# Layer 1 PSUM layout: placement of the accumulator, the edge-term tile and the attention coefficients, with the copies and waits around them

A Trainium2 kernel in raw Bass, reviewed for correctness before it was run.

## The reference

~~~python
import numpy as np
import jax
import jax.numpy as jnp
def _softmax(x, axis=-1):
    return jax.nn.softmax(x, axis=axis)
def _gelu(x):
    return jax.nn.gelu(x, approximate=True)
def _silu(x):
    return jax.nn.silu(x)
def _sigmoid(x):
    return jax.nn.sigmoid(x)
def _layernorm(x, axis=-1, eps=1e-05):
    m = jnp.mean(x, axis=axis, keepdims=True)
    v = jnp.var(x, axis=axis, keepdims=True)
    return (x - m) / jnp.sqrt(v + eps)
def _scatter_add(tgt, idx, src, axis=0):
    return tgt.at[idx].add(src)
def _segment_sum(src, seg, n):
    return jax.ops.segment_sum(src, seg, n)
kernel_name = 'mk_gnn_preln_d4_gnn_r8_87cd6f'
def setup_inputs(seed: int=0):
    np.random.seed(seed)
    _w = jnp.asarray
    def _rec_inputs():
        import jax
        import jax.numpy as jnp
        _gk = jax.random.key(seed)
        x = -0.0005121 + 1.001 * jax.random.normal(jax.random.fold_in(_gk, 1), (12500, 32), jnp.float32)
        src = jax.random.randint(jax.random.fold_in(_gk, 2), (200000,), 0, 12500, jnp.int32)
        dst = jnp.minimum((12500 * jax.random.uniform(jax.random.fold_in(_gk, 3), (200000,)) ** 2.0).astype(jnp.int32), 99999)
        _o = jnp.argsort(dst, stable=True)
        src = src[_o]
        dst = dst[_o]
        edge_attr_32 = -9.77346e-05 + 0.999888 * jax.random.normal(jax.random.fold_in(_gk, 12), (200000, 32), jnp.float32)
        edge_type_86 = jax.random.randint(jax.random.fold_in(_gk, 14), (200000,), 0, 86, jnp.int32)
        edge_weight = jax.random.uniform(jax.random.fold_in(_gk, 15), (200000,), jnp.float32, 0.0, 0.999999)
        return (x, src, dst, edge_attr_32, edge_type_86, edge_weight)
    x, src, dst, edge_attr_32, edge_type_86, edge_weight = _rec_inputs()
    def _L0_gnn_setup():
        import jax, jax.numpy as jnp
        import numpy as np
        N_NODES = 12500
        N_EDGES = 200000
        D = 32
        key = jax.random.key(seed)
        k1, k2, k3, k4, k5 = jax.random.split(key, 5)
        node_inputs = jax.random.normal(k1, (N_NODES, D), dtype=jnp.float32)
        edge_inputs = jax.random.normal(k2, (N_EDGES, D), dtype=jnp.float32)
        src = jax.random.randint(k3, (N_EDGES,), 0, N_NODES, dtype=jnp.int32)
        dst = jax.random.randint(k4, (N_EDGES,), 0, N_NODES, dtype=jnp.int32)
        lim = 1.0 / np.sqrt(D)
        W = jax.random.uniform(k5, (D, D), minval=-lim, maxval=lim, dtype=jnp.float32)
        b = jnp.zeros((D,), dtype=jnp.float32)
        eps = jnp.zeros((1,), dtype=jnp.float32)
        return {'node_inputs': node_inputs, 'edge_inputs': edge_inputs, 'src': src, 'dst': dst, 'W': W, 'b': b, 'eps': eps}
    _L0_gnn_all = _L0_gnn_setup()
    _L0_gnn_in = {k: v for k, v in _L0_gnn_all.items() if k in ('W', 'b', 'eps')}
    del _L0_gnn_all
    def _L1_gnn_setup():
        import jax, jax.numpy as jnp
        import numpy as np
        N_NODES = 6250
        N_EDGES = 100000
        INP_DIM = 32
        OUT_DIM = 32
        ATTN_DIM = 32
        NUM_RELS = 86
        NUM_BASES = 16
        GAMMA = 0.0
        key = jax.random.key(seed)
        ks = jax.random.split(key, 12)
        return {'h': jax.random.normal(ks[0], (N_NODES, INP_DIM), jnp.float32), 'weight': jax.random.normal(ks[1], (NUM_BASES, INP_DIM, OUT_DIM), jnp.float32), 'w_comp': jax.random.normal(ks[2], (NUM_RELS, NUM_BASES), jnp.float32), 'self_loop_weight': jax.random.normal(ks[3], (INP_DIM, OUT_DIM), jnp.float32), 'A1_w': jax.random.normal(ks[4], (ATTN_DIM, INP_DIM), jnp.float32), 'A1_b': jax.random.normal(ks[5], (ATTN_DIM,), jnp.float32), 'A2_w': jax.random.normal(ks[6], (ATTN_DIM, INP_DIM), jnp.float32), 'A2_b': jax.random.normal(ks[7], (ATTN_DIM,), jnp.float32), 'rel_emb': jax.random.normal(ks[8], (NUM_RELS, ATTN_DIM), jnp.float32), 'src': jax.random.randint(ks[9], (N_EDGES,), 0, N_NODES, jnp.int32), 'dst': jax.random.randint(ks[10], (N_EDGES,), 0, N_NODES, jnp.int32), 'etype': jax.random.randint(ks[11], (N_EDGES,), 0, NUM_RELS, jnp.int32)}
    _L1_gnn_all = _L1_gnn_setup()
    _L1_gnn_in = {k: v for k, v in _L1_gnn_all.items() if k in ('weight', 'w_comp', 'self_loop_weight', 'A1_w', 'A1_b', 'A2_w', 'A2_b', 'rel_emb')}
    del _L1_gnn_all
    def _L2_gnn_setup():
        import jax, jax.numpy as jnp
        import numpy as np
        N = 6250
        E = 200000
        F_IN = 32
        F_OUT = 32
        key = jax.random.key(seed)
        k_x, k_ei, k_norm, k_w, k_b = jax.random.split(key, 5)
        x = jax.random.normal(k_x, (N, F_IN), dtype=jnp.float32)
        edge_index = jax.random.randint(k_ei, (2, E), 0, N, dtype=jnp.int64)
        norm = jax.random.uniform(k_norm, (E,), dtype=jnp.float32)
        W = jax.random.normal(k_w, (F_IN, F_OUT), dtype=jnp.float32) / np.sqrt(F_IN)
        b = jax.random.normal(k_b, (F_OUT,), dtype=jnp.float32) * 0.01
        return {'x': x, 'edge_index': edge_index, 'norm': norm, 'W': W, 'b': b}
    _L2_gnn_all = _L2_gnn_setup()
    _L2_gnn_in = {k: v for k, v in _L2_gnn_all.items() if k in ('W', 'b')}
    del _L2_gnn_all
    def _L3_gnn_setup():
        import jax, jax.numpy as jnp
        import numpy as np
        N_NODES = 12500
        N_EDGES = 200000
        IN_FEAT = 32
        OUT_FEAT = 32
        key = jax.random.key(seed)
        k1, k2, k3, k4 = jax.random.split(key, 4)
        feat = jnp.ones((N_NODES, IN_FEAT), dtype=jnp.float32)
        src = jax.random.randint(k1, (N_EDGES,), 0, N_NODES, dtype=jnp.int64)
        dst = jax.random.randint(k2, (N_EDGES,), 0, N_NODES, dtype=jnp.int64)
        W = jax.random.normal(k3, (OUT_FEAT, IN_FEAT), dtype=jnp.float32) * 0.05
        b = jax.random.normal(k4, (OUT_FEAT,), dtype=jnp.float32) * 0.05
        return {'feat': feat, 'src': src, 'dst': dst, 'W': W, 'b': b}
    _L3_gnn_all = _L3_gnn_setup()
    _L3_gnn_in = {k: v for k, v in _L3_gnn_all.items() if k in ('W', 'b')}
    del _L3_gnn_all
    return {'x': x, 'src': src, 'dst': dst, 'edge_attr_32': edge_attr_32, 'edge_type_86': edge_type_86, 'edge_weight': edge_weight, 'L0_gnn_W': _L0_gnn_in['W'], 'L0_gnn_b': _L0_gnn_in['b'], 'L0_gnn_eps': _L0_gnn_in['eps'], 'L1_gnn_weight': _L1_gnn_in['weight'], 'L1_gnn_w_comp': _L1_gnn_in['w_comp'], 'L1_gnn_self_loop_weight': _L1_gnn_in['self_loop_weight'], 'L1_gnn_A1_w': _L1_gnn_in['A1_w'], 'L1_gnn_A1_b': _L1_gnn_in['A1_b'], 'L1_gnn_A2_w': _L1_gnn_in['A2_w'], 'L1_gnn_A2_b': _L1_gnn_in['A2_b'], 'L1_gnn_rel_emb': _L1_gnn_in['rel_emb'], 'L2_gnn_W': _L2_gnn_in['W'], 'L2_gnn_b': _L2_gnn_in['b'], 'L3_gnn_W': _L3_gnn_in['W'], 'L3_gnn_b': _L3_gnn_in['b']}
def reference(x, src, dst, edge_attr_32, edge_type_86, edge_weight, L0_gnn_W, L0_gnn_b, L0_gnn_eps, L1_gnn_weight, L1_gnn_w_comp, L1_gnn_self_loop_weight, L1_gnn_A1_w, L1_gnn_A1_b, L1_gnn_A2_w, L1_gnn_A2_b, L1_gnn_rel_emb, L2_gnn_W, L2_gnn_b, L3_gnn_W, L3_gnn_b):
    import jax
    import jax.numpy as jnp
    def _L0_gnn_ref(node_inputs, edge_inputs, src, dst, W, b, eps):
        import jax, jax.numpy as jnp
        import numpy as np
        N_NODES = 12500
        N_EDGES = 200000
        D = 32
        msg = jax.nn.relu(node_inputs[src] + edge_inputs)
        agg = jax.ops.segment_sum(msg, dst, num_segments=N_NODES)
        h = (1.0 + eps[0]) * node_inputs + agg
        return h @ W.T + b
    def _L1_gnn_ref(h, weight, w_comp, self_loop_weight, A1_w, A1_b, A2_w, A2_b, rel_emb, src, dst, etype):
        import jax, jax.numpy as jnp
        import numpy as np
        N_NODES = 6250
        N_EDGES = 100000
        INP_DIM = 32
        OUT_DIM = 32
        ATTN_DIM = 32
        NUM_RELS = 86
        NUM_BASES = 16
        GAMMA = 0.0
        E = src.shape[0]
        N = h.shape[0]
        x = h[src]
        y = h[dst]
        c = w_comp[etype]
        xb = jnp.einsum('ei,bio->ebo', x, weight)
        msg = jnp.einsum('eb,ebo->eo', c, xb)
        x_hat = x @ A1_w.T + A1_b
        y_hat = y @ A2_w.T + A2_b + rel_emb[etype]
        scale = jnp.sqrt(jnp.asarray(INP_DIM, h.dtype))
        a = jnp.tanh(jax.nn.relu(jnp.sum(x_hat * y_hat, axis=-1) / scale))
        a = jnp.where(a > GAMMA, a, jnp.zeros_like(a))
        nei = jax.ops.segment_sum(a[:, None] * msg, dst, num_segments=N)
        last_e = jax.ops.segment_max(jnp.arange(E, dtype=jnp.int32), dst, num_segments=N)
        last_e = jnp.clip(last_e, 0, E - 1)
        curr = h[src[last_e]] @ self_loop_weight
        in_deg = jax.ops.segment_sum(jnp.ones((E,), h.dtype), dst, num_segments=N)
        h_new = jnp.where((in_deg > 0)[:, None], nei + curr, jnp.zeros_like(nei))
        return jax.nn.relu(h_new)
    def _L2_gnn_ref(x, edge_index, norm, W, b):
        import jax, jax.numpy as jnp
        import numpy as np
        N = 6250
        E = 200000
        F_IN = 32
        F_OUT = 32
        x_j = x[edge_index[0]]
        msg = norm[:, None] * x_j
        agg = jax.ops.segment_sum(msg, edge_index[1], num_segments=x.shape[0])
        return jax.nn.relu(agg @ W + b)
    def _L3_gnn_ref(feat, src, dst, W, b):
        import jax, jax.numpy as jnp
        import numpy as np
        N_NODES = 12500
        N_EDGES = 200000
        IN_FEAT = 32
        OUT_FEAT = 32
        msgs = feat[src]
        h_N = jax.ops.segment_sum(msgs, dst, num_segments=feat.shape[0])
        return jnp.einsum('nf,of->no', h_N, W) + b
    edge_index = jnp.stack([src, dst])
    h = jnp.maximum(_layernorm(x, axis=-1), 0.0)
    x = x + _L0_gnn_ref(h, edge_attr_32, src, dst, L0_gnn_W, L0_gnn_b, L0_gnn_eps)
    h = jnp.maximum(_layernorm(x, axis=-1), 0.0)
    x = x + _L1_gnn_ref(h, L1_gnn_weight, L1_gnn_w_comp, L1_gnn_self_loop_weight, L1_gnn_A1_w, L1_gnn_A1_b, L1_gnn_A2_w, L1_gnn_A2_b, L1_gnn_rel_emb, src, dst, edge_type_86)
    h = jnp.maximum(_layernorm(x, axis=-1), 0.0)
    x = x + _L2_gnn_ref(h, edge_index, edge_weight, L2_gnn_W, L2_gnn_b)
    h = jnp.maximum(_layernorm(x, axis=-1), 0.0)
    x = x + _L3_gnn_ref(h, src, dst, L3_gnn_W, L3_gnn_b)
    return x
_drawn_inputs = setup_inputs
def setup_inputs(seed=0):
    import zlib
    import numpy as np
    out = dict(_drawn_inputs(seed))
    spreads = {'L0_gnn_b': (0.0, 0.1)}
    factors = {'edge_weight': 4.898, 'L2_gnn_b': 200.0, 'L3_gnn_b': 56.022}
    for name, (base, spread) in spreads.items():
        noise = np.random.default_rng([zlib.crc32(name.encode()), seed]).standard_normal(out[name].shape)
        drawn = base * np.exp(spread * noise) if base else spread * noise
        out[name] = jnp.asarray(drawn.astype(out[name].dtype))
    for name, factor in factors.items():
        out[name] = (out[name] * factor).astype(out[name].dtype)
    return out
~~~

## The kernel before

This version passed the check below.

Parts that the change does not touch are left out, as marked.

~~~python
import concourse.bass as bass
from concourse import mybir
from contextlib import ExitStack
F32 = mybir.dt.float32
I32 = mybir.dt.int32
BF16 = mybir.dt.bfloat16
ALU = mybir.AluOpType
ACT = mybir.ActivationFunctionType
AX = mybir.AxisListType
P = 128
N_NODES, N_EDGES, D = 12500, 200000, 32
RELS, BASES = 86, 16
EPS = 1e-5
BLOCKS = -(-N_NODES // P)
LAST_NODES = N_NODES - (BLOCKS - 1) * P
TILES = -(-N_EDGES // P)
ROWCH = -(-TILES // P)
FULL_CH = TILES // P
TAIL_TILES = N_EDGES // P - FULL_CH * P
HALF = N_EDGES - (N_EDGES // P) * P
WB = 8
EXN = BLOCKS - 1
EXW = -(-BLOCKS // WB) - 1
EXTRAS = EXN + EXW
LOTS, HB = 4, 4
BODY = LOTS * HB
STEPS_N = -(-(EXN + TILES) // BODY) * BODY
STEPS_W = -(-(TILES + EXW) // BODY) * BODY
FIRST = (EXN, 0, EXN, EXN)
COLS = EXN + STEPS_W
XW = EXN + TILES
LAST_LOTS = -(-((TILES + EXW - 1) % BODY + 1) // HB)
C = tuple(n // BODY for n in (STEPS_W, STEPS_N, STEPS_W, STEPS_W))
BEFORE = tuple(sum(C[:l]) for l in range(5))
MAIN = (N_EDGES // P) // BODY
TAIL = STEPS_W - MAIN * BODY
P1_LOTS = -(-BLOCKS // 4)
FAR = float(1 << 20)
FEAT = BLOCKS * D
BANK = 512
GROUPS = -(-BLOCKS // 4)
BANKS = -(-FEAT // BANK)
BLOCKS_IN = BANK // D
MSG = D * BASES
ROW1 = MSG + D
PROD = MSG + 3 * D
WINW = -(-BLOCKS // WB)
ID0, ID = WINW * WB * D, 2 * WB
ORDER = (0, 1, 2, 0, 1)
PASSES = ((0, (0, 0, 0, 1)), (1, (1, 1, 2, 2)))
AHEAD = 2
YC = BASES + D
def gnn(nc, x_in, src, dst, edge_attr, etype, weight, W0, b0, eps0, W1, wcomp, wself, A1, A1b, A2, A2b,
        relemb, W2, b2, W3, b3, out):
    tableD = [nc.dram_tensor(f"table{l}", (BLOCKS * P, ROW1 if l == 1 else D), F32, kind="Internal").ap()
              for l in range(4)]
    selfD = nc.dram_tensor("self_loop_table", (BLOCKS * P, D), F32, kind="Internal").ap()
    rowsD = nc.dram_tensor("edge_rows", (ROWCH * P, 4 * P), F32, kind="Internal").ap()
    stepsD = nc.dram_tensor("step_rows", (STEPS_N, 2 * P), BF16, kind="Internal").ap()
    windowN = nc.dram_tensor("step_window_narrow", (STEPS_N, 1), I32, kind="Internal").ap()
    windowW = nc.dram_tensor("step_window_wide", (STEPS_W, 1), I32, kind="Internal").ap()
    attrD = nc.dram_tensor("attr_tail", (TAIL * P, D), F32, kind="Internal").ap()
    ctx = ExitStack()
    with ctx:
        ctx.enter_context(nc.allow_non_contiguous_dma("small weights and window offsets"))
        def sb(name, shape, dt=F32):
            return ctx.enter_context(nc.sbuf_tensor(name, shape, dt))
        def sem(name):
            return ctx.enter_context(nc.semaphore(name))
# ... lines 70 to 80 left out
        DLOC, BLK, WGT, SRC = range(4)
# ... lines 82 to 90 left out
        RSRC, DST, RWGT, ETY = range(4)
# ... lines 92 to 114 left out
        bias1 = sb("bias1", [P, 2 * D])
        relc = sb("relc", [P, YC])
        relparts = sb("relparts", [P, 3, YC], BF16)
        relrest = sb("relrest", [P, 2, YC])
        unused = sb("unused", [1, 4, LOTS, 4])
        opeps = sb("opeps", [P, 1])
        small = sb("small", [P, 6, BLOCKS])
        arena = sb("arena", [P, 19600])
        used = [0]
        def region(n, dt=F32):
            a = arena[:, used[0]:used[0] + n]
            used[0] += n
            return a if dt == F32 else a.bitcast(dt)
        raw = region(4 * ROWCH * P, I32).rearrange("p (a c e) -> p a c e", a=4, c=ROWCH)
        rows = region(ROWCH * 4 * P).rearrange("p (c a e) -> p c a e", c=ROWCH, a=4)
        rloc = region(ROWCH * P).rearrange("p (c e) -> p c e", c=ROWCH)
        wloc = region(ROWCH * P).rearrange("p (c e) -> p c e", c=ROWCH)
        rbf = region(ROWCH * P, BF16).rearrange("p (c a e) -> p c a e", c=ROWCH, a=2)
        xrow = region(4 * P).rearrange("p (a e) -> p a e", a=4)
        xattr = arena[:, 0:P * D]
        xloc = region(P)
        xbf = region(P, BF16).rearrange("p (a e) -> p a e", a=2)
        padbf = region(P, BF16)
        tcol = region(16)
        tcoli = region(16, I32)
        firstw = region(4 * ROWCH).rearrange("p (a c) -> p a c", a=4)
        firstwi = region(4 * ROWCH, I32).rearrange("p (a c) -> p a c", a=4)
        tmpi = arena[:, P * D:P * D + 2 * COLS].bitcast(I32).rearrange("p (a s) -> p a s", a=2)
        before = tT[:, 0:ROWCH * EXTRAS].rearrange("p (c w) -> p c w", c=ROWCH)
        wnat = tT[:, ROWCH * EXTRAS:ROWCH * EXTRAS + (BASES + 1) * D].rearrange("p (b o) -> p b o", b=BASES + 1)
        tflat = t[:, :, :].rearrange("p b f -> p (b f)")
        wrest, wsplit = tflat[:, 0:PROD], tflat[:, PROD:4 * PROD].bitcast(BF16)[:, 0:3 * PROD].rearrange(
            "p (a f) -> p a f", a=3)
        used[0] = 0
        wmsg = arena[:, P * D:P * D + BODY * WB * D].rearrange("p (h u w f) -> p h u w f", h=LOTS, u=HB, w=WB)
        onehotb = arena[:, P * D + BODY * WB * D:P * D + BODY * (WB * D + P // 2)].bitcast(BF16).rearrange(
            "p (h u n) -> p h u n", h=LOTS, u=HB)
        g1 = region(LOTS * HB * ROW1).rearrange("p (h u f) -> p h u f", h=LOTS, u=HB)
        prods = [v.rearrange("p (u o b) -> p u o b", u=HB, o=D) for v in (region(HB * MSG), tT[:, 0:HB * MSG])]
        rowb = region(LOTS * HB * P, BF16).rearrange("p (h u a e) -> p h u a e", h=LOTS, u=HB, a=2)
        nodeT = region(LOTS * HB * P).rearrange("p (h u e) -> p h u e", h=LOTS, u=HB)
        relT = region(LOTS * HB * P // 2, BF16).rearrange("p (h u e) -> p h u e", h=LOTS, u=HB)
        off = region(HB * 2 * P).rearrange("p (u a e) -> p u a e", u=HB, a=2)
        yc = region(LOTS * HB * YC).rearrange("p (h u f) -> p h u f", h=LOTS, u=HB)
        yprod = region(2 * HB * D).rearrange("p (u f) -> p u f", f=D)
        coef = region(LOTS * HB * BASES).rearrange("p (h u b) -> p h u b", h=LOTS, u=HB)
        score = region(LOTS * HB)
        att = region(LOTS * HB)
        away = region(HB * P).rearrange("p (u n) -> p u n", u=HB)
        assert used[0] <= 19600, used[0]
        trow = arena[:, 0:16 * ROW1].rearrange("p (r f) -> p r f", r=16)
        hparts = arena[:, 16 * ROW1:16 * ROW1 + BLOCKS * len(ORDER) * D // 2].bitcast(BF16).rearrange(
            "p (b a f) -> p b a f", b=BLOCKS, a=len(ORDER))
        partsT = tT[:, 0:6 * BANK].bitcast(BF16).rearrange("p (r b a n) -> p r b a n", r=6, b=4, a=2)
        y = t
        ps = ctx.enter_context(nc.psum_tensor("ps", [P, 8 * BANK], F32))
        acc = ps[:, 0:FEAT]
        W7 = 7 * BANK
        mask, wmask = (ps[:, W7 + a * BODY * WB:W7 + (a + 1) * BODY * WB].rearrange("p (h u w) -> p h u w", h=LOTS, u=HB)
                       for a in range(2))
        iota_ps = ps[:, W7 + BANK - P:W7 + BANK]
        ps7 = ps[:, 7 * BANK:7 * BANK + HB * YC].rearrange("p (u f) -> p u f", u=HB)
        def parts_bank(g):
            at = (6 + g % 2) * BANK
            return ps[:, at:at + BANK].bitcast(BF16).rearrange("p (b a n) -> p b a n", b=4, a=2)
        def after(i, k, n, end):
            return None if end and k + n >= LOTS else (i + (k + n) // LOTS, (k + n) % LOTS)
        x_loaded = sem("x_loaded")
        loaded = sem("weights_loaded")
        ends_loaded = sem("edge_ends_loaded")
        kinds_loaded = sem("edge_kinds_loaded")
        rows_cast = sem("rows_cast")
        pads_set = sem("pads_set")
        consts = sem("consts_ready")
        ident_ready = sem("identity_ready")
        dve_chain = sem("dve_chain")
        wts_T = sem("weights_transposed")
# ... lines 192 to 260 left out
        def _(sp):
# ... lines 262 to 320 left out
            def put_windows(of):
                sp.dma_start(window[:, 0:of.shape[0]], of.rearrange("s a -> a s")).then_inc(window_loaded, 16)
            put_windows(windowW)
            sp.wait_ge(extra_attr, 32)
# ... lines 325 to 365 left out
        def _(pool):
# ... lines 367 to 370 left out
            pool.memset(x[:, BLOCKS - 1, :], 0.0).then_inc(pads_set, 1)
            pool.iota(iota_i[:, :], pattern=[[1, P]], base=0, channel_multiplier=0).then_inc(pads_set, 1)
            pool.iota(part_i[:, :], pattern=[[0, 1]], base=0, channel_multiplier=1).then_inc(pads_set, 1)
            pool.memset(ident[:, :], 0.0).then_inc(ident_ready, 1)
            pool.wait_ge(ident_ready, 1)
# ... lines 376 to 378 left out
            for j in range(4):
# ... lines 380 to 382 left out
                pool.dma_start(wdiag[q, 1, q], W2).then_inc(loaded, 16)
                pool.dma_start(wnat[q, 0:BASES, :], W1.rearrange("b i o -> i b o")).then_inc(loaded, 16)
                pool.dma_start(wnat[q, BASES, :], wself).then_inc(loaded, 16)
                pool.dma_start(anat[:, 0, j, :], A1).then_inc(loaded, 16)
                pool.dma_start(anat[:, 1, j, :], A2).then_inc(loaded, 16)
            pool.dma_start(bias1[:, 0:D], A1b.partition_broadcast(P)).then_inc(loaded, 16)
            pool.dma_start(bias1[:, D:], A2b.partition_broadcast(P)).then_inc(loaded, 16)
            for k, b in enumerate((b0, b2, b3)):
                pool.dma_start(biasrow[:, k, :], b.rearrange("(a f) -> a f", a=1)).then_inc(loaded, 16)
            pool.dma_start(relc[0:RELS, 0:BASES], wcomp).then_inc(loaded, 16)
            pool.dma_start(relc[0:RELS, BASES:YC], relemb).then_inc(loaded, 16)
            pool.dma_start(opeps[:, :], eps0.partition_broadcast(P)).then_inc(loaded, 16)
            pool.wait_ge(extra_ready, 1)
# ... lines 396 to 400 left out
            X = slice(0, EXW)
# ... lines 402 to 440 left out
        def _(act):
# ... lines 442 to 444 left out
            def square(l, b):
                act.wait_ge(centered, BANKS * l + b + 1)
                nc.scalar.activation(tf[:, columns(b)], hf[:, columns(b)], ACT.Square).then_inc(squared, 1)
            def norm(l, done):
                for b in range(done, BANKS):
# ... lines 450 to 453 left out
            act.wait_ge(ends_loaded, 9 * 16)
            nc.scalar.copy(rows[:, :, DST, :], raw[:, 0]).then_inc(rows_cast, 1)
            act.wait_ge(kinds_loaded, 6 * 16)
            nc.scalar.copy(rows[:, :, ETY, :], raw[:, 3]).then_inc(rows_cast, 1)
            nc.scalar.copy(rbf[:, :, 1, :], raw[:, 3]).then_inc(local_ready, 1)
            act.wait_ge(src_T, 1)
            for b in range(-(-ROWCH // 4)):
# ... lines 461 to 489 left out
            def linear(l, q):
                def sums(b):
                    nc.scalar.copy(tf[:, columns(b)], ps[:, columns(b)]).then_inc(t_ready, 1)
                if l:
                    for k in range(LOTS):
# ... lines 495 to 503 left out
                if l < 3:
                    norm(l + 1, BANKS - 3)
            def next_lot(l, i, k, end):
                if end and l != 1 and k >= LAST_LOTS:
                    act.wait_ge(idx_ready[k], BEFORE[l + 1])
                    act.wait_ge(gathered[l][k], i * 64)
                else:
                    act.wait_ge(gathered[l][k], i * 64 + 64)
                if not end:
                    lot(l, i + 1, k)
                elif l < 3:
                    lot(l + 1, 0, k)
            def lots(l):
                with act.Fori(0, C[l] - 1) as i:
                    for k in range(LOTS):
                        next_lot(l, i, k, False)
                for k in range(LOTS):
                    next_lot(l, C[l] - 1, k, True)
            act.wait_ge(tabs_ready, 2)
            lots(0)
            linear(0, 0)
            def high(b):
                w = slice(b * BLOCKS_IN, min((b + 1) * BLOCKS_IN, BLOCKS))
                act.wait_ge(h_ready, BANKS + b + 1)
                for at in (0, 3):
                    last = nc.scalar.copy(hparts[:, w, at, :], h[:, w, :])
                last.then_inc(high_ready, 1)
            def middle(b):
                w = slice(b * BLOCKS_IN, min((b + 1) * BLOCKS_IN, BLOCKS))
                act.wait_ge(rest_ready, b + 1)
                for at in (1, 4):
                    last = nc.scalar.copy(hparts[:, w, at, :], t[:, w, :])
                last.then_inc(mid_ready, 1)
            def copy_parts(g):
                n = min(4, BLOCKS - 4 * g)
                act.wait_ge(partsT_done, g + 1)
                nc.scalar.copy(partsT[:, g % 6, 0:n], parts_bank(g)[:, 0:n]).then_inc(partsT_copied, 1)
            for b in range(2):
                high(b)
# ... lines 543 to 545 left out
            for g in range(GROUPS):
                for b in range(4 * g, min(4 * g + 4, BLOCKS)):
                    act.wait_ge(p1_done, b + 1)
                    if b >= 16 and b % 4 == 0:
                        act.wait_ge(p1_out[b // 4 % LOTS], 16 * (b // 16))
                    at = (b % 3) * 2 * BANK
                    nc.scalar.copy(trow[:, b % 16, 0:MSG // 2], ps[:, at:at + MSG // 2]).then_inc(p1_copied, 1)
                if g + AHEAD < GROUPS:
                    copy_parts(g + AHEAD)
                b = g // 4 + 2
                if b < BANKS and g % 4 < 2:
                    (high, middle)[g % 4](b)
            def copy_yc(i, k):
                act.wait_ge(yc_done[k], i + 2)
                act.wait_ge(coef_ready[k // 2], i + 1)
                nc.scalar.copy(yc[:, k], ps7).then_inc(yc_copied, 1)
            def attention(i, p):
                act.wait_ge(score_ready[p], i + 1)
                w = slice(2 * p * HB, (2 * p + 2) * HB)
                nc.scalar.activation(att[:, w], score[:, w], ACT.Tanh, scale=float(D) ** -0.5).then_inc(att_ready[p], 1)
            def selector_distances(i, k):
                act.wait_ge(steps_loaded[k], i * 16 + 16)
                act.wait_ge(sel_ready[(k - 1) % LOTS], i + (1 if k == 0 else 2))
                nc.scalar.activation(off[:, :, :, :], rowb[:, k], ACT.Abs, scale=-1.0, bias=part[:, 0:1]
                                     ).then_inc(off_ready[k], 1)
            def selectors(i, k):
                act.wait_ge(off_ready[k], i + 1)
                act.wait_ge(yc_done[k], i + 1)
                nc.scalar.activation(nodeT[:, k], off[:, :, 0, :], ACT.Relu, scale=-1.0, bias=ones[:, 0:1]
                                     ).then_inc(node_sel_ready[k], 1)
                nc.scalar.activation(relT[:, k], off[:, :, 1, :], ACT.Relu, scale=-1.0, bias=ones[:, 0:1]
                                     ).then_inc(sel_ready[k], 1)
            def self_lot(i):
                nc.scalar.copy(selfidx[:, :], selfi[:, bass.ds(i, 1)]).then_inc(self_idx_ready, 1)
            def self_loop(i):
                act.wait_ge(self_gathered, i * 16 + 16)
                nc.scalar.activation(h[:, bass.ds(i, 1), :], selfrow[:, :].unsqueeze(1), ACT.Identity,
                                     scale=has_edge[:, bass.ds(i, 1)]).then_inc(self_used, 1)
                self_lot(i + 1)
            def body1(i, end):
                for k in range(LOTS):
                    ahead = [after(i, k, n, end) for n in range(5)]
                    if k == 0:
                        next_lot(1, i, 0, end)
                    if k + 1 < LOTS:
                        next_lot(1, i, k + 1, end)
                    for u in range(HB):
                        last = nc.scalar.activation(away[:, u, :], iota[:, :], ACT.Abs, scale=-1.0,
                                                    bias=tabs[:, DLOC, bass.ds(i * BODY + (k * HB + u), 1)])
                    last.then_inc(away_ready[k], 1)
                    if ahead[4]:
                        selector_distances(*ahead[4])
                    act.wait_ge(away_ready[k], i + 1)
                    act.wait_ge(mm_done[k], i + (BEFORE[1] + 1))
                    nc.scalar.activation(onehot[:, k], away[:, :, :], ACT.Relu, scale=-1.0, bias=ones[:, 0:1]
                                         ).then_inc(onehot_ready[k], 1)
                    if ahead[4]:
                        selectors(*ahead[4])
                    if k % 2 == 1 and ahead[1]:
                        attention(ahead[1][0], ahead[1][1] // 2)
                    if ahead[3]:
                        copy_yc(*ahead[3])
                    act.wait_ge(onehot_ready[k], i + 1)
            for k in range(4):
                selector_distances(0, k)
                selectors(0, k)
            for k in range(3):
                copy_yc(0, k)
            attention(0, 0)
            act.wait_ge(self_found, 1)
            self_lot(0)
            with act.Fori(0, BLOCKS) as i:
                body1(i, False)
                self_loop(i)
            with act.Fori(BLOCKS, C[1] - 1) as i:
                body1(i, False)
            body1(C[1] - 1, True)
            norm(2, 0)
            lots(2)
# ... lines 625 to 628 left out
        def _(dve):
            chain = [0]
            def step(ins):
                chain[0] += 1
                ins.then_inc(dve_chain, 1)
                dve.wait_ge(dve_chain, chain[0])
            tt, ts, cp = nc.vector.tensor_tensor, nc.vector.tensor_scalar, nc.vector.tensor_copy
            nc.vector.memset(nat[:, :, :], 0.0).then_inc(consts, 1)
            nc.vector.memset(wdiag[:, 1, :], 0.0).then_inc(consts, 1)
# ... lines 638 to 645 left out
            nc.vector.memset(tabs[:, DLOC, XW:STEPS_N], FAR)
            free = [s[k] for s in (row_used, msg_ready, mm_done, sel_ready, yc_done) for k in range(LOTS)] + coef_ready + [yc_copied]
            for n, s in enumerate(free):
                nc.vector.memset(msg[:, 0, 0, n:n + 1], 0.0).then_inc(s, 1)
            nc.vector.memset(msg[:, 0, 1, 0:1], 0.0).then_inc(self_idx_ready, BEFORE[1])
            nc.vector.memset(msg[:, 0, 1, 1:2], 0.0).then_inc(self_used, BEFORE[1] + 1)
            dve.wait_ge(pads_set, 6)
            cp(iota[:, :], iota_i[:, :])
            cp(iota_ps, iota_i[:, :])
            step(cp(part[:, :], part_i[:, :]))
            nc.vector.tensor_scalar_add(part1[:, :], part[:, :], 1.0)
# ... lines 657 to 661 left out
            def norm(l, residual):
# ... lines 663 to 667 left out
                for turn in range(BANKS + 3):
# ... lines 669 to 674 left out
                    if 0 <= b < BANKS:
                        w, wide = of(b)
                        dve.wait_ge(mean_ready, BANKS * l + b + 1)
                        stt(h[:, w, :], wide(total_), -1.0 / D, x[:, w, :], ALU.mult, ALU.add).then_inc(centered, 1)
                    b = turn - 1
                    if 0 <= b < BANKS:
# ... lines 681 to 685 left out
                step(last)
                ts(var, var, 1.0 / D, EPS, ALU.mult, ALU.add).then_inc(var_ready, 1)
                dve.wait_ge(std_ready, l + 1)
                step(nc.vector.reciprocal(r, std))
# ... lines 690 to 717 left out
            X = slice(0, EXTRAS)
# ... lines 719 to 791 left out
            W = slice(EXN, COLS)
# ... lines 793 to 816 left out
            def body0(i, lots_):
                for k in range(lots_):
                    masks(0, i, k)
                    dve.wait_ge(gathered[0][k], i * 64 + 64)
                    dve.wait_ge(attr_loaded[k], i * 16 + 16)
                    tt(total[:, k], grow[:, k], attr[:, k], ALU.add).then_inc(row_used[k], 1)
                    onehots(i, k, onehot)
                    onehots(i, k, onehotb)
# ... lines 825 to 836 left out
            def linear_residual(q, relu):
                def add(b):
                    w = columns(b)
                    dve.wait_ge(lin_done, BANKS * q + b + 1)
# ... lines 841 to 853 left out
            nc.vector.tensor_single_scalar(has_edge[:, :], selfv[:, :], 1.0, ALU.min)
            ts(selfi[:, :], selfv[:, :], -1.0, 0.0, ALU.add, ALU.max).then_inc(self_found, 1)
            for b in range(BANKS):
                w = columns(b)
# ... lines 858 to 861 left out
            def rest(b):
                w = slice(b * BLOCKS_IN, min((b + 1) * BLOCKS_IN, BLOCKS))
                dve.wait_ge(high_ready, b + 1)
                tt(r1[:, w, :], h[:, w, :], hparts[:, w, 0, :], ALU.subtract).then_inc(rest_ready, 1)
            def low(b):
                w = slice(b * BLOCKS_IN, min((b + 1) * BLOCKS_IN, BLOCKS))
                dve.wait_ge(mid_ready, b + 1)
                tt(hparts[:, w, 2, :], r1[:, w, :], hparts[:, w, 1, :], ALU.subtract).then_inc(parts_ready, 1)
            r1 = t
            for b in range(2):
                rest(b)
                low(b)
            for g in range(GROUPS):
# ... lines 875 to 886 left out
                if b < BANKS and g % 4 < 2:
                    (rest, low)[g % 4](b)
            def score_terms(i, p, first=False):
                for k in (2 * p, 2 * p + 1):
                    dve.wait_ge(gathered[1][k], i * 64 + 64)
                dve.wait_ge(yc_copied, i * LOTS + (2 * p + 3))
                if not first:
                    dve.wait_ge(score_ready[1 - p], i + p)
                tt(yprod[:, :, :], pair(p, g1)[:, :, MSG:ROW1], pair(p, yc)[:, :, BASES:YC], ALU.mult
                   ).then_inc(yprod_ready[p], 1)
            def score_sum(i, p):
# ... lines 898 to 900 left out
            def coefficients(i, p):
                dve.wait_ge(att_ready[p], i + 1)
                w = slice(2 * p * HB, (2 * p + 2) * HB)
                nc.vector.scalar_tensor_tensor(pair(p, coef), att[:, w].unsqueeze(2).to_broadcast([P, 2 * HB, BASES]),
                                               0.0, pair(p, yc)[:, :, 0:BASES], ALU.max, ALU.mult
                                               ).then_inc(coef_ready[p], 1)
            def products(i, k):
                dve.wait_ge(msg_ready[(k - 2) % LOTS], i + (BEFORE[1] + (1 if k < 2 else 2)))
                tt(prods[k % 2][:, :, :, :], g1[:, k, :, 0:MSG].rearrange("p u (o b) -> p u o b", o=D),
                   coef[:, k].unsqueeze(2).to_broadcast([P, HB, D, BASES]), ALU.mult).then_inc(row_used[k], 1)
            def messages(i, k):
                dve.wait_ge(row_used[k], i + (BEFORE[1] + 2))
                dve.wait_ge(mm_done[k], i + (BEFORE[1] + 1))
                nc.vector.reduce_sum(msg[:, k], prods[k % 2][:, :, :, :], AX.X).then_inc(msg_ready[k], 1)
            def body1(i, end):
                for k in (0, 2):
                    ahead = after(i, k, 2, end)
                    if ahead:
                        ahead = (ahead[0], ahead[1] // 2)
                    dve.wait_ge(coef_ready[k // 2], i + 2)
                    products(i, k)
                    products(i, k + 1)
                    if ahead:
                        score_terms(*ahead)
                        score_sum(*ahead)
                    messages(i, k)
                    if ahead:
                        coefficients(*ahead)
                    messages(i, k + 1)
            score_terms(0, 0, first=True)
            score_sum(0, 0)
            coefficients(0, 0)
            with dve.Fori(0, C[1] - 1) as i:
                body1(i, False)
            body1(C[1] - 1, True)
            scattered(1)
            step(cp(iota_ps, iota[:, :]))
            dve.wait_ge(self_used, BEFORE[1] + 1 + BLOCKS)
            def add_self(b):
                w = columns(b)
                step(tt(hf[:, w], acc[:, w], hf[:, w], ALU.add))
                return nc.vector.scalar_tensor_tensor(xf[:, w], hf[:, w], 0.0, xf[:, w], ALU.max, ALU.add)
            norm(2, add_self)
            def body2(i, lots_):
                for k in range(lots_):
                    masks(2, i, k)
                    onehots(i, k, onehot)
                    dve.wait_ge(masked[k], i + (C[0] + 1))
                    tt(wmask[:, k], mask[:, k], per_edge(WGT, i, k), ALU.mult).then_inc(weighted[k], 1)
                    dve.wait_ge(gathered[2][k], i * 64 + 64)
                    dve.wait_ge(weighted[k], i + 1)
                    spread(k, grow, wmask)
            wide_layer(2, body2)
            norm(3, linear_residual(1, True))
            def body3(i, lots_):
                for k in range(lots_):
                    masks(3, i, k)
                    onehots(i, k, onehot)
                    dve.wait_ge(gathered[3][k], i * 64 + 64)
                    dve.wait_ge(masked[k], i + (C[0] + C[2] + 1))
                    spread(k, grow, mask)
            wide_layer(3, body3)
            last_add = linear_residual(2, False)
            for b in range(BANKS):
                last_add(b).then_inc(added, 1)
        @block.tensor
        def _(pe):
            mm = nc.tensor.matmul
            pe.wait_ge(consts, 8)
            pe.wait_ge(ident_ready, 2)
            pe.wait_ge(before_ready, 1)
            for c in range(ROWCH):
                last = mm(ps[0:EXTRAS, 7 * BANK:7 * BANK + 1], before[:, c, :], ones[:, 0:1], start=(c == 0),
                          stop=(c == ROWCH - 1))
            last.then_inc(count_done, 1)
            pe.wait_ge(rows_ready, 1)
            for c in range(ROWCH):
                n = P if c < FULL_CH else TILES - FULL_CH * P
                last = nc.tensor.transpose(ps[:, c * P:c * P + n], rows[0:n, c, RSRC, :], ident[0:n, 0:n])
            last.then_inc(src_T, 1)
# ... lines 981 to 990 left out
            for c in range(ROWCH + 1):
                n = P if c < FULL_CH else TILES - FULL_CH * P if c == FULL_CH else EXTRAS
                if c > FULL_CH:
                    pe.wait_ge(xlocal_ready, 1)
                if c >= 7:
                    pe.wait_ge(tabs_copied, c - 6)
                if c > FULL_CH:
                    of = ((DLOC, xloc[0:n, :]), (WGT, xrow[0:n, RWGT, :]), (SRC, xrow[0:n, RSRC, :]))
                else:
                    of = ((DLOC, rloc[0:n, c, :]), (BLK, wloc[0:n, c, :]), (WGT, rows[0:n, c, RWGT, :]))
                for a, v in of:
                    at = (c % 7) * BANK + a * P
                    last = nc.tensor.transpose(ps[:, at:at + n], v, ident[0:n, 0:n])
                last.then_inc(tabs_T, 1)
            pe.wait_ge(tabs_copied, ROWCH + 1)
            pe.wait_ge(wts_ready, 1)
            pe.wait_ge(window_loaded, 16)
            def clear():
                for b in range(BANKS):
                    mm(ps[:, b * BANK:(b + 1) * BANK], zeros[0:1, 0:P], zeros[0:1, :], start=True, stop=True,
                       skip_group_check=True)
            def windows(i, n):
                _, w = nc.values_load_multi_w_load_instructions(
                    window[0:1, bass.ds(i * BODY, n)], engines=(mybir.EngineType.PE,), min_val=0,
                    max_val=(BLOCKS - 1) * D, skip_runtime_bounds_check_because="windows of nodes below N_NODES")
                return w
            def scatter(l, i, k, w, of):
                pe.wait_ge(msg_ready[k], i + (BEFORE[l] + 2))
                for u in range(HB):
                    rhs = of[:, k, u] if l == 1 else of[:, k, u].rearrange("p w f -> p (w f)")
                    last = mm(ps[:, bass.ds(w[u], rhs.shape[-1])], onehot[:, k, u, :], rhs, start=False, stop=True,
                              skip_group_check=True)
                    if l == 0:
                        last = mm(ps[:, bass.ds((w[u] >> (WB * D // ID).bit_length() - 1) + ID0, ID)],
                                  onehotb[:, k, u, :], lastrow[:, k, u].rearrange("p a b -> p (a b)"),
                                  start=False, stop=True, skip_group_check=True)
                last.then_inc(mm_done[k], 1)
            def scatters(l):
                with pe.Fori(0, C[l] - 1) as i:
                    w = windows(i, BODY)
                    for k in range(LOTS):
                        scatter(l, i, k, w[k * HB:], wmsg)
                w = windows(C[l] - 1, LAST_LOTS * HB)
                for k in range(LAST_LOTS):
                    scatter(l, C[l] - 1, k, w[k * HB:], wmsg)
            def transposes(of, b):
                for g in range(4 * b, min(4 * b + 4, GROUPS)):
                    n = min(P, FEAT - g * P)
                    last = nc.tensor.transpose(ps[0:n, g * P:(g + 1) * P], of[:, g * P:g * P + n], ident[:, :])
                last.then_inc(hT_done, 1)
            tf, hf = (v[:, :, :].rearrange("p b f -> p (b f)") for v in (t, h))
            def linear(q, w, bias):
                for turn in range(BANKS + 1):
# ... lines 1044 to 1047 left out
                    if b < 0:
                        continue
                    n = min(BANK, FEAT - b * BANK)
                    pe.wait_ge(hT_copied, BANKS * q + b + 1)
                    mm(ps[:, b * BANK:b * BANK + n], ones[0:1, :], biasrow[:, bias, :].unsqueeze(1).to_broadcast([1, n // D, D]), start=True, stop=False,
                       skip_group_check=True)
                    for g in range(4 * b, min(4 * b + 4, GROUPS)):
                        m = min(P, FEAT - g * P)
                        last = mm(ps[:, g * P:g * P + m], tT[0:m, g * P:(g + 1) * P], wdiag[0:m, w, 0:m],
                                  start=False, stop=True, skip_group_check=True)
                    last.then_inc(lin_done, 1)
            clear()
            scatters(0)
            linear(0, 0, 0)
            def transpose_parts(g):
                four = range(4 * g, min(4 * g + 4, BLOCKS))
                pe.wait_ge(parts_ready, four[-1] // BLOCKS_IN + 1)
                for b in four:
                    for k, (first, _) in enumerate(PASSES):
                        last = nc.tensor.transpose(parts_bank(g)[:, b % 4, k, :],
                                                   hparts[:, b, first:first + 4, :].rearrange("p a f -> p (a f)"),
                                                   identb[:, :])
                last.then_inc(partsT_done, 1)
            for g in range(AHEAD):
                transpose_parts(g)
            for g in range(GROUPS):
                pe.wait_ge(partsT_copied, g + 1)
                for b in range(4 * g, min(4 * g + 4, BLOCKS)):
                    if b >= 3:
                        pe.wait_ge(p1_copied, b - 2)
                        pe.wait_ge(p1_biased, b - 2)
                    at = (b % 3) * 2 * BANK
                    for k in range(2):
                        lhsT = partsT[:, g % 6, b % 4, k, :]
                        mm(ps[:, at:at + MSG // 2], lhsT, wparts[:, k, 0:MSG // 2], start=(k == 0), stop=(k == 1))
                        last = mm(ps[:, at + BANK:at + BANK + PROD - MSG // 2], lhsT, wparts[:, k, MSG // 2:],
                                  start=(k == 0), stop=(k == 1))
                    last.then_inc(p1_done, 1)
                if g + AHEAD < GROUPS:
                    transpose_parts(g + AHEAD)
            pe.wait_ge(p1_copied, BLOCKS)
            pe.wait_ge(p1_biased, BLOCKS)
            clear()
            def edge_terms(i, k, w, n):
                pe.wait_ge(node_sel_ready[k], i + 1)
                pe.wait_ge(sel_ready[k], i + 2)
                pe.wait_ge(yc_copied, n)
                for u in range(HB):
                    for part_ in range(3):
                        mm(ps7[:, u, :], relT[:, k, u, :], relparts[:, part_, :], start=(part_ == 0), stop=False,
                           skip_group_check=True)
                    last = mm(ps7[:, u, BASES:YC], nodeT[:, k, u, :], yf[:, bass.ds(w[u], D)], start=False, stop=True,
                              skip_group_check=True)
                last.then_inc(yc_done[k], 1)
            yf = tf
            def body1(i, end):
                w = windows(i, BODY if end else BODY + LOTS * HB)
                for k in range(LOTS):
                    if after(i, k, LOTS, end):
                        edge_terms(*after(i, k, LOTS, end), w[(k + LOTS) * HB:], i * LOTS + (k + LOTS + 1))
                    pe.wait_ge(onehot_ready[k], i + 1)
                    scatter(1, i, k, w[k * HB:], msg)
            pe.wait_ge(window_loaded, 32)
            w = windows(0, LOTS * HB)
            for k in range(LOTS):
                edge_terms(0, k, w[k * HB:], k + 1)
            with pe.Fori(0, C[1] - 1) as i:
                body1(i, False)
            body1(C[1] - 1, True)
            pe.wait_ge(added, 3 * BANKS)
            clear()
            pe.wait_ge(window_loaded, 48)
            scatters(2)
            linear(1, 1, 1)
            pe.wait_ge(added, 4 * BANKS)
            clear()
            scatters(3)
            linear(2, 2, 2)
_INS = ['x', 'src', 'dst', 'edge_attr_32', 'edge_type_86', 'edge_weight', 'L0_gnn_W', 'L0_gnn_b', 'L0_gnn_eps',
        'L1_gnn_weight', 'L1_gnn_w_comp', 'L1_gnn_self_loop_weight', 'L1_gnn_A1_w', 'L1_gnn_A1_b', 'L1_gnn_A2_w',
        'L1_gnn_A2_b', 'L1_gnn_rel_emb', 'L2_gnn_W', 'L2_gnn_b', 'L3_gnn_W', 'L3_gnn_b']
def kernel(**inputs):
# ... lines 1130 to 1132 left out
    from concourse.bass_utils import run_bass_kernel_spmd as _run
    nc = _bacc.Bacc("TRN2", target_bir_lowering=False, num_devices=1)
    arrays, args = {}, []
    for name in _INS:
        a = _np.ascontiguousarray(inputs[name])
        arrays[f"in_{name}"] = a
        args.append(nc.dram_tensor(f"in_{name}", a.shape, _mybir.dt.from_np(a.dtype), kind="ExternalInput").ap())
    out = nc.dram_tensor("out_nodes", (N_NODES, D), F32, kind="ExternalOutput").ap()
# ... lines 1141 to 1144 left out
~~~

## The change

The change repacks PSUM for the relational attention layer. The attention coefficients leave the SBUF arena for PSUM bank 0, the edge-term tile moves from bank 7 to bank 1, and the node accumulator is pushed to the top of PSUM as `acc1`. The scalar engine copies the edge terms out earlier in each lot, before the one-hot is formed. An added `yc_copied` wait on the tensor engine keeps scatters into bank 1 apart from that copy, and the PSUM iota is rebuilt only after the layer's residual has been read.

~~~diff
--- before.py
+++ after.py
@@ -156,9 +156,8 @@
         relT = region(LOTS * HB * P // 2, BF16).rearrange("p (h u e) -> p h u e", h=LOTS, u=HB)
         off = region(HB * 2 * P).rearrange("p (u a e) -> p u a e", u=HB, a=2)
         yc = region(LOTS * HB * YC).rearrange("p (h u f) -> p h u f", h=LOTS, u=HB)
         yprod = region(2 * HB * D).rearrange("p (u f) -> p u f", f=D)
-        coef = region(LOTS * HB * BASES).rearrange("p (h u b) -> p h u b", h=LOTS, u=HB)
         score = region(LOTS * HB)
         att = region(LOTS * HB)
         away = region(HB * P).rearrange("p (u n) -> p u n", u=HB)
         assert used[0] <= 19600, used[0]
@@ -172,9 +171,11 @@
         W7 = 7 * BANK
         mask, wmask = (ps[:, W7 + a * BODY * WB:W7 + (a + 1) * BODY * WB].rearrange("p (h u w) -> p h u w", h=LOTS, u=HB)
                        for a in range(2))
         iota_ps = ps[:, W7 + BANK - P:W7 + BANK]
-        ps7 = ps[:, 7 * BANK:7 * BANK + HB * YC].rearrange("p (u f) -> p u f", u=HB)
+        acc1 = ps[:, 8 * BANK - FEAT:8 * BANK]
+        yc_ps = ps[:, BANK:BANK + HB * YC].rearrange("p (u f) -> p u f", u=HB)
+        coef = ps[:, 0:BODY * BASES].rearrange("p (h u b) -> p h u b", h=LOTS, u=HB)
         def parts_bank(g):
             at = (6 + g % 2) * BANK
             return ps[:, at:at + BANK].bitcast(BF16).rearrange("p (b a n) -> p b a n", b=4, a=2)
         def after(i, k, n, end):
@@ -557,9 +558,9 @@
                     (high, middle)[g % 4](b)
             def copy_yc(i, k):
                 act.wait_ge(yc_done[k], i + 2)
                 act.wait_ge(coef_ready[k // 2], i + 1)
-                nc.scalar.copy(yc[:, k], ps7).then_inc(yc_copied, 1)
+                nc.scalar.copy(yc[:, k], yc_ps).then_inc(yc_copied, 1)
             def attention(i, p):
                 act.wait_ge(score_ready[p], i + 1)
                 w = slice(2 * p * HB, (2 * p + 2) * HB)
                 nc.scalar.activation(att[:, w], score[:, w], ACT.Tanh, scale=float(D) ** -0.5).then_inc(att_ready[p], 1)
@@ -594,18 +595,18 @@
                                                     bias=tabs[:, DLOC, bass.ds(i * BODY + (k * HB + u), 1)])
                     last.then_inc(away_ready[k], 1)
                     if ahead[4]:
                         selector_distances(*ahead[4])
+                    if ahead[3]:
+                        copy_yc(*ahead[3])
                     act.wait_ge(away_ready[k], i + 1)
                     act.wait_ge(mm_done[k], i + (BEFORE[1] + 1))
                     nc.scalar.activation(onehot[:, k], away[:, :, :], ACT.Relu, scale=-1.0, bias=ones[:, 0:1]
                                          ).then_inc(onehot_ready[k], 1)
                     if ahead[4]:
                         selectors(*ahead[4])
                     if k % 2 == 1 and ahead[1]:
                         attention(ahead[1][0], ahead[1][1] // 2)
-                    if ahead[3]:
-                        copy_yc(*ahead[3])
                     act.wait_ge(onehot_ready[k], i + 1)
             for k in range(4):
                 selector_distances(0, k)
                 selectors(0, k)
@@ -933,15 +934,15 @@
             with dve.Fori(0, C[1] - 1) as i:
                 body1(i, False)
             body1(C[1] - 1, True)
             scattered(1)
-            step(cp(iota_ps, iota[:, :]))
             dve.wait_ge(self_used, BEFORE[1] + 1 + BLOCKS)
             def add_self(b):
                 w = columns(b)
-                step(tt(hf[:, w], acc[:, w], hf[:, w], ALU.add))
+                step(tt(hf[:, w], acc1[:, w], hf[:, w], ALU.add))
                 return nc.vector.scalar_tensor_tensor(xf[:, w], hf[:, w], 0.0, xf[:, w], ALU.max, ALU.add)
             norm(2, add_self)
+            step(cp(iota_ps, iota[:, :]))
             def body2(i, lots_):
                 for k in range(lots_):
                     masks(2, i, k)
                     onehots(i, k, onehot)
@@ -1004,10 +1005,10 @@
                 last.then_inc(tabs_T, 1)
             pe.wait_ge(tabs_copied, ROWCH + 1)
             pe.wait_ge(wts_ready, 1)
             pe.wait_ge(window_loaded, 16)
-            def clear():
-                for b in range(BANKS):
+            def clear(first=0):
+                for b in range(first, first + BANKS):
                     mm(ps[:, b * BANK:(b + 1) * BANK], zeros[0:1, 0:P], zeros[0:1, :], start=True, stop=True,
                        skip_group_check=True)
             def windows(i, n):
                 _, w = nc.values_load_multi_w_load_instructions(
@@ -1017,10 +1018,10 @@
             def scatter(l, i, k, w, of):
                 pe.wait_ge(msg_ready[k], i + (BEFORE[l] + 2))
                 for u in range(HB):
                     rhs = of[:, k, u] if l == 1 else of[:, k, u].rearrange("p w f -> p (w f)")
-                    last = mm(ps[:, bass.ds(w[u], rhs.shape[-1])], onehot[:, k, u, :], rhs, start=False, stop=True,
-                              skip_group_check=True)
+                    last = mm((acc1 if l == 1 else ps)[:, bass.ds(w[u], rhs.shape[-1])], onehot[:, k, u, :], rhs,
+                              start=False, stop=True, skip_group_check=True)
                     if l == 0:
                         last = mm(ps[:, bass.ds((w[u] >> (WB * D // ID).bit_length() - 1) + ID0, ID)],
                                   onehotb[:, k, u, :], lastrow[:, k, u].rearrange("p a b -> p (a b)"),
                                   start=False, stop=True, skip_group_check=True)
@@ -1086,18 +1087,18 @@
                 if g + AHEAD < GROUPS:
                     transpose_parts(g + AHEAD)
             pe.wait_ge(p1_copied, BLOCKS)
             pe.wait_ge(p1_biased, BLOCKS)
-            clear()
+            clear(1)
             def edge_terms(i, k, w, n):
                 pe.wait_ge(node_sel_ready[k], i + 1)
                 pe.wait_ge(sel_ready[k], i + 2)
                 pe.wait_ge(yc_copied, n)
                 for u in range(HB):
                     for part_ in range(3):
-                        mm(ps7[:, u, :], relT[:, k, u, :], relparts[:, part_, :], start=(part_ == 0), stop=False,
+                        mm(yc_ps[:, u, :], relT[:, k, u, :], relparts[:, part_, :], start=(part_ == 0), stop=False,
                            skip_group_check=True)
-                    last = mm(ps7[:, u, BASES:YC], nodeT[:, k, u, :], yf[:, bass.ds(w[u], D)], start=False, stop=True,
+                    last = mm(yc_ps[:, u, BASES:YC], nodeT[:, k, u, :], yf[:, bass.ds(w[u], D)], start=False, stop=True,
                               skip_group_check=True)
                 last.then_inc(yc_done[k], 1)
             yf = tf
             def body1(i, end):
@@ -1105,8 +1106,9 @@
                 for k in range(LOTS):
                     if after(i, k, LOTS, end):
                         edge_terms(*after(i, k, LOTS, end), w[(k + LOTS) * HB:], i * LOTS + (k + LOTS + 1))
                     pe.wait_ge(onehot_ready[k], i + 1)
+                    pe.wait_ge(yc_copied, i * LOTS + (k + LOTS + 2) if after(i, k, LOTS, end) else C[1] * LOTS + 1)
                     scatter(1, i, k, w[k * HB:], msg)
             pe.wait_ge(window_loaded, 32)
             w = windows(0, LOTS * HB)
             for k in range(LOTS):
~~~

## The check

The check is the build for the chip, then a run in the instruction-level simulator with its race detector on. The run must end, and the outputs must be finite and agree with the reference within bounds. The ways it can end:

A. it passes
B. a data race: two accesses to the same memory (SBUF, PSUM or DRAM) that nothing orders, a PSUM bank conflict among them
C. a semaphore race: a wait that different increments can meet, or an increment or clear that is not ordered with a wait and can change what the wait sees
D. deadlock or hang: instructions wait on each other for ever, whether the build finds the cycle, the simulator stops, or the run times out
E. NaN or inf turns up in an output or on the way
F. wrong values: finite, but they differ from the reference by more than the check allows
G. a read of memory that was never written or still holds another tile's data, or an access out of bounds
H. the build refuses the kernel: no space, an operand or instruction that the hardware rules do not allow, or a check of the builder such as low-precision accumulation
I. the chip stops the program with an error

## The review, before the run

**Layout in numbers.** `BLOCKS` is 98, so `FEAT` is 3136 columns, which is six banks plus 64 columns. `acc1 = ps[:, 8 * BANK - FEAT:8 * BANK]` covers columns 960 to 4095. Its first 64 columns, node blocks 0 and 1, lie in bank 1 (512 to 1023), and the rest fills banks 2 to 7. `yc_ps` takes columns 512 to 703, also in bank 1. `coef` takes columns 0 to 255 of bank 0. No bytes overlap. A 32-column scatter never crosses a bank, because 960 is a multiple of 32. The highest window, 3104, ends exactly at 4096.

**Written-bits in bank 1 (least trusted).**
- `clear(1)` zeroes banks 1 to 7 and sets their bits. Every layer 1 scatter then uses `start=False` and relies on those bits.
- `edge_terms` issues `mm(yc_ps[:, u, :], ..., start=(part_ == 0), ...)`, four starts per lot.
- The Trainium skill, page "PSUM — Partial Sum Buffer", states that a starting matmul clears the bits of the whole 2 KiB bank on every quadrant it writes, not only those of its own columns. The output has 128 partitions, so columns 960 to 1023 lose their bits in all four quadrants.
- In `body1`, `edge_terms` for lot n+4 runs immediately before `scatter` of lot n. The first scatter of each lot into block 0 or block 1 therefore overwrites the partial sum, writing zeros for nodes that tile lacks.
- In the old layout `ps7` had bank 7 to itself, so its starts cleared nothing that was still accumulating.
- `dst` is a squared uniform. Block 0 receives about 200000·sqrt(128/12500) ≈ 20,200 edges, or 158 tiles, or about 40 lots. Blocks 0 and 1 together receive about 28,600 edges.
- Only contributions after the last overwrite survive. These are the nodes of highest degree, so their neighbour sums are mostly lost. The values stay finite, and the error spreads through layers 2 and 3.
- `skip_group_check=True` silences the group check. The new `yc_copied` wait orders accesses but does not restore bits.

**Bank 1 access conflicts.** `yc_copied` starts at 1, and copying lot m brings it to m+2. The scatter of lot n waits for `i * LOTS + (k + LOTS + 2)` = n+6, so lot n+4 is already out. The next `edge_terms` follows in tensor-engine order. The last trip waits for `C[1] * LOTS + 1`, the exact total. ACT never reads bank 1 while PE writes it.

**Deadlock.** Scatter n needs the copy of lot n+4, which ACT makes in its iteration n+1, before that iteration's `mm_done` wait. That copy needs `coef_ready` for lot n's pair. Those coefficients follow `messages` of earlier lots, which need older scatters only. In the last trip, lot (C−1, 3) is copied in ACT iteration k=0. No cycle was found.

**`coef` in bank 0.** Only DVE uses this bank during the layer. Earlier ACT reads of bank 0 are ordered through `p1_copied`, then PE, `yc_done` and `yc_copied`. `products` takes one PSUM input, and `coef_ready[0]` must reach 2 before the first read. Overwrites follow `products` through the `row_used` waits in `messages`.

**Earlier `copy_yc`.** It still waits for `coef_ready`, so the old `yc` slot has been consumed.

**Bank 7.** All `partsT_copied` waits precede `clear(1)`. `iota_ps` now overlaps `acc1`, but it is rewritten after `norm(2, add_self)` and before `body2`. Layer 2's `clear()` waits for `added` and touches banks 0 to 6 only.

**Residual read.** `acc1[:, w]` spans two banks in every instruction but the last, and no PE write is in flight after `scattered(1)`.

**Arena.** Dropping `coef` shifts `score`, `att` and `away` down by 256 columns, still over setup buffers that are dead by then.

The failing place is the shared bank 1. The run should finish cleanly with wrong numbers.

A 7%, B 3%, C 1%, D 3%, E 1%, F 82%, G 1%, H 1%, I 1%.

Forecast: F

## The result

The version gave wrong values.

~~~text
output 0 (12500, 32): relative error 5.072e-01 (under 2e-2 is asked for); farthest at (0, 27): 68.79768371582031 for 7084.904296875
~~~

## Why

**The fault.** Three lines together put an accumulator and a repeatedly started group in one PSUM bank.

- `acc1 = ps[:, 8 * BANK - FEAT:8 * BANK]` begins at column 4096 − 3136 = 960. Its first 64 columns, node blocks 0 and 1, lie in bank 1 (columns 512 to 1023).
- `yc_ps = ps[:, BANK:BANK + HB * YC]` takes columns 512 to 703 of the same bank.
- `mm(yc_ps[:, u, :], ..., start=(part_ == 0), ...)` starts a group for each of the four values of `u` in every lot.

The Trainium skill, page "PSUM — Partial Sum Buffer", says that a starting matmul clears the written-bits of the whole 2 KiB bank on every quadrant it writes. The data stays. A later matmul without a start overwrites wherever the bit is clear. The edge terms write all 128 partitions, so each start clears the bits of columns 960 to 1023 everywhere.

**Order of events.** `clear(1)` leaves banks 1 to 7 zeroed with their bits set. In PE's `body1`, the call `edge_terms(*after(i, k, LOTS, end), ...)` stands before `scatter(1, i, k, w[k * HB:], msg)`. In every trip but the last, each lot's scatter therefore follows four fresh starts in bank 1. The scatter uses `start=False`. Its first matmul into block 0 of that lot replaces all 128 partitions of the block's 32 columns. A node with no edge in that tile receives zero.

**The message.** The edges are sorted by `dst`. Node 0 receives about 200000 · sqrt(1/12500) ≈ 1,790 edges, some 14 tiles. Block 0 receives about 158 tiles. After node 0's edges end, many further lots scatter into block 0, and each replaces node 0's sum with zero. The layer 1 neighbour sum of that node is lost. The tool reports its farthest point at row 0, with 68.80 against 7084.90. That is the row the arithmetic predicts and a loss of nearly the whole value. Rows of high degree sum many messages, so losing those sums fits a relative error of 0.507. Layers 2 and 3 gather from the damaged rows and carry the error on.

**Why the old layout held.** `acc` filled columns 0 to 3135 and `ps7` sat in bank 7. No start touched a bank that was still accumulating.

**Repair (not run).** No repair is shown. The smallest supported one returns `coef` to the arena region it had before and gives `yc_ps` the columns from 0, alone in bank 0. The arena had room for that region in the version that passed. `acc1`, `clear(1)` and the wait counts can stay. This removes the cause, because after `clear(1)` no start then falls in banks 1 to 7 until the layer's sums have been read.

Placing `yc_ps` beside `coef` in bank 0 would fit (256 + 192 = 448 columns) and would spare the accumulator. However, no printed wait keeps DVE's use of `coef` apart from PE's writes, so that would invite a bank conflict. Dropping the start alone would add each lot's edge terms to those of the lot before.

**Lines without a part in it.** The earlier `copy_yc`, the later `cp(iota_ps, ...)` and `acc1` in `add_self` do not cause the error. The added `yc_copied` wait orders accesses in time and cannot bring the bits back.

**Not settled.** The run does not give the error per row, so the split between blocks 0 and 1 and the later spread is unknown. The four padding steps at the end have windows set in lines left out, and they could overwrite more. No run shows that this is the only fault.

## On a chip

It would do harm on a chip: the Trainium skill, page "PSUM — Partial Sum Buffer", reports this clearing over bank and quadrants as measured on trn2, with wrong sums and no error raised. The chip itself was not run.

## The review in hindsight

The review named the cause and the letter. Two steps decided it. It worked out that `acc1` begins at column 960, so that 64 of its columns share bank 1 with `yc_ps`. It then asked what `start=(part_ == 0)` clears, instead of stopping at the finding that no bytes overlap.

It also separated the new `yc_copied` wait, which orders accesses, from the written-bits, which the wait cannot restore.

It could have gone one step further. "Only contributions after the last overwrite survive" combined with sorted `dst` says that the lowest nodes end with a neighbour sum of zero, which points at row 0 before any run.

## What to carry to other kernels

When a PSUM layout is repacked, list by bank, not by column, every matmul with a start and every accumulation that is still open. A start clears the written-bits of its whole 2 KiB bank on the quadrants it writes, so disjoint columns do not protect a running sum. Check especially an accumulator whose length is not a whole number of banks, since its odd end may share a bank with scratch. Waits between the engines do not help, and in this case, with `skip_group_check=True`, it was the comparison with the reference that reported it.
